# A change to a kernel

A Trainium2 kernel in raw Bass. Each change is traced through the code before it is run; then its result is given, and at the end why.

## The inputs

The reference program's inputs, by name, type and shape:

~~~text
L0_attn_x: float32 [16, 512, 128]
L0_attn_Wq: float32 [128, 128]
L0_attn_bq: float32 [128]
L0_attn_Wkd: float32 [128, 64]
L0_attn_bkd: float32 [64]
L0_attn_Wku: float32 [32, 256]
L0_attn_bku: float32 [256]
L0_attn_Wo: float32 [128, 128]
L0_attn_bo: float32 [128]
L0_ffn_w_gate: int32 [384, 128]
L0_ffn_w_up: int32 [384, 128]
L0_ffn_w_down: int32 [128, 384]
L1_attn_w_qkv: float32 [128, 384]
L1_attn_w_out: float32 [128, 128]
L1_attn_b_out: float32 [128]
L1_ffn_W_up: float32 [64, 1024]
L1_ffn_A_up: float32 [64, 64, 32]
L1_ffn_B_up: float32 [64, 64, 32]
L1_ffn_scale_up: float32 [1]
L1_ffn_bias_up: float32 [4096]
L1_ffn_W_down: float32 [64, 4096]
L1_ffn_A_down: float32 [64, 32, 64]
L1_ffn_B_down: float32 [64, 32, 64]
L1_ffn_scale_down: float32 [1]
L1_ffn_bias_down: float32 [1024]
~~~

## The kernel

This version passes the check below. Parts that the changes do not touch are left out, as marked.

~~~python
from contextlib import ExitStack
import numpy as np
import concourse.bass as bass
from concourse import mybir
F32 = mybir.dt.float32
BF16 = mybir.dt.bfloat16
I32 = mybir.dt.int32
U32 = mybir.dt.uint32
ALU = mybir.AluOpType
ACT = mybir.ActivationFunctionType
AX = mybir.AxisListType
P = 128
D = 128
RUN = 64
TOK = P * RUN
CH = 4
NCH = RUN // CH
HID = 384
HB = HID // P
EPS = 1e-5
BATCH, SEQ, HEADS, HD = 16, 512, 16, 8
# ... lines 22 to 31 left out
    def sb(self, name, shape, dt=F32):
        return self.stack.enter_context(self.nc.sbuf_tensor(f"{self.name}_{name}", shape, dt))
# ... lines 34 to 44 left out
    def link(ins):
        n[0] += 1
        ins.then_inc(sem, 1)
        eng.wait_ge(sem, n[0])
    return link
def pass_waits(eng, sem):
    eng.sem_inc(sem, 1)
def setup(nc, keep, a):
    with Stage(nc, "setup") as st:
# ... lines 54 to 84 left out
        def _(dve):
            dve.wait_ge(loaded_w, 48)
            for n in ("gate", "up", "down"):
                nc.vector.tensor_scalar(deq[n][:, :, :].rearrange("p h d -> p (h d)"), raw[n][:, :],
                                        1.0 / 127.0, None, ALU.mult).then_inc(dequantized, 1)
# ... lines 90 to 100 left out
def layer_norm_stats(nc, keep, name):
    x, mean, rstd = keep["x"], keep["mean"], keep["rstd"]
    with Stage(nc, name) as st:
# ... lines 104 to 108 left out
        def _(dve):
# ... lines 110 to 124 left out
            nc.vector.tensor_tensor(var[:, :], var[:, :], diff[:, :], ALU.add).then_inc(var_ready, 1)
# ... lines 126 to 134 left out
def ffn(nc, keep, name):
    x, ident = keep["x"], keep["ident"]
    with Stage(nc, name) as st:
# ... lines 138 to 140 left out
        hT = [st.sb(f"hT{k}", [P, HB, CH * P]) for k in range(2)]
        turn_ps, down_ps = st.ps("turn", [P, CH, P]), st.ps("downp", [P, CH, D])
# ... lines 143 to 145 left out
        silu_ready, h_ready, down_ready, added = (st.sem(n) for n in ("silu_ready", "h_ready", "down_ready", "added"))
        block = st.block()
        @block.vector
        def _(dve):
# ... lines 150 to 155 left out
            def hidden(c, k, ring=True):
                if ring:
                    dve.wait_ge(down_ready, c - 1)
                for h in range(HB):
                    dve.wait_ge(silu_ready, c * HB + h + 1)
                    nc.vector.tensor_tensor(hT[k][:, h, :], silu[h][:, :], up_ps[h][:, :], ALU.mult)\
                      .then_inc(h_ready, 1)
            def add(c):
                dve.wait_ge(down_ready, c + 1)
                xs = x[:, bass.ds(c * CH, CH), :]
                nc.vector.scalar_tensor_tensor(out=xs, in0=down_ps[:, :, :], scalar=0.5, in1=xs,
                                               op0=ALU.mult, op1=ALU.add).then_inc(added, 1)
# ... lines 168 to 188 left out
        def _(pe):
# ... lines 190 to 196 left out
            def gate_up(c, k, ring=True):
                pe.wait_ge(xnT_ready, c + 1)
                for h in range(HB):
                    if ring:
                        pe.wait_ge(h_ready, (c - 1) * HB + h + 1)
# ... lines 202 to 204 left out
            def down(c, k, ring=True):
                pe.wait_ge(h_ready, (c + 1) * HB)
# ... lines 207 to 233 left out
        def _(act):
            def copy_turned(c, k, ring=True):
# ... lines 236 to 238 left out
                nc.scalar.copy(xnT[k][:, :], turn_ps[:, :, :].rearrange("p a b -> p (a b)")).then_inc(xnT_ready, 1)
            def gates(c, ring=True):
                for h in range(HB):
                    act.wait_ge(gated, c * HB + h + 1)
                    if ring:
                        act.wait_ge(h_ready, (c - 1) * HB + h + 1)
# ... lines 245 to 267 left out
def mla_project(nc, keep, a, st0, name):
    x, ident = keep["x"], keep["ident"]
    xnT, q_dram, k_dram, v_dram = st0
    with Stage(nc, name + "t") as st:
        xn = [st.sb(f"xn{k}", [P, CH, D]) for k in range(2)]
        turn_ps = [st.ps(f"turn{k}", [P, CH, P]) for k in range(2)]
        xn_ready, turned, copied = (st.sem(n) for n in ("xn_ready", "turned", "copied"))
# ... lines 275 to 290 left out
        def _(pe):
            def turn(c, k, ring=True):
                pe.wait_ge(xn_ready, c + 1)
                if ring:
                    pe.wait_ge(copied, c - 1)
# ... lines 296 to 304 left out
        def _(act):
            with act.Fori(0, NCH // 2) as j:
                for k in range(2):
                    c = 2 * j + k
                    act.wait_ge(turned, c + 1)
                    nc.scalar.copy(xnT_runs[:, :, bass.ds(c * CH, CH)].rearrange("d p t -> d t p"),
                                   turn_ps[k][:, :, :]).then_inc(copied, 1)
            act.wait_ge(copied, NCH)
    with Stage(nc, name + "p") as st:
# ... lines 314 to 320 left out
        part = [[st.sb(f"{n}part{k}", [P, 3, SEQ], BF16) for k in range(2)] for n in "qk"]
# ... lines 322 to 338 left out
        def _(sp):
# ... lines 340 to 347 left out
            def store(b, k, first):
                for n, (dram, order) in enumerate(((q_dram, Q_PART), (k_dram, K_PART))):
                    sp.wait_ge(part3, 2 * b + n + 1)
                    for s in range(SLOTS):
                        sp.dma_start(dram[:, 16 * s:16 * s + 16, bass.ds(b * SEQ, SEQ)],
                                     part[n][k][:, order[s], :]).then_inc(parts_stored[k], 16)
# ... lines 354 to 360 left out
        def _(pool):
# ... lines 362 to 367 left out
            def split(b, k, first):
                for n in range(2):
# ... lines 370 to 372 left out
                    nc.gpsimd.tensor_tensor(rest1[n][k][:, :], whole[n][k][:, :], part[n][k][:, 0, :],
                                            ALU.subtract).then_inc(left1, 1)
                for n in range(2):
                    pool.wait_ge(part2, 2 * b + n + 1)
                    nc.gpsimd.tensor_tensor(rest2[n][k][:, :], rest1[n][k][:, :], part[n][k][:, 1, :],
                                            ALU.subtract).then_inc(left2, 1)
            batches(pool, split)
        @block.scalar
        def _(act):
            def evacuate(b, k, first):
# ... lines 383 to 388 left out
                for n, (ps, mm) in enumerate(((q_ps, q_mm), (k_ps, k_mm))):
# ... lines 390 to 392 left out
                    if n == 0:
                        nc.scalar.activation(whole[n][k][:, :], ps[:, :], ACT.Identity, bias=bq[:, 0:1],
                                             scale=HD ** -0.5).then_inc(whole_ready, 1)
# ... lines 396 to 401 left out
        def _(dve):
            dve.wait_ge(wloaded, 96)
            nc.vector.tensor_scalar(bq[:, :], bq[:, :], HD ** -0.5, None, ALU.mult).then_inc(scaled, 1)
            def work(b, k, first):
# ... lines 406 to 410 left out
                for n in range(2):
# ... lines 412 to 414 left out
                    nc.vector.tensor_copy(part[n][k][:, 0, :], whole[n][k][:, :]).then_inc(part1, 1)
# ... lines 416 to 419 left out
                for n in range(2):
                    dve.wait_ge(left1, 2 * b + n + 1)
                    nc.vector.tensor_copy(part[n][k][:, 1, :], rest1[n][k][:, :]).then_inc(part2, 1)
                for n in range(2):
                    dve.wait_ge(left2, 2 * b + n + 1)
                    nc.vector.tensor_copy(part[n][k][:, 2, :], rest2[n][k][:, :]).then_inc(part3, 1)
# ... lines 426 to 457 left out
def mla_attend(nc, keep, a, st0, name):
    ident, identb = keep["ident"], keep["identb"]
    xnT, q_dram, k_dram, v_dram = st0
    with Stage(nc, name) as st:
# ... lines 462 to 481 left out
        cleared, consts = st.sem("cleared"), st.sem("consts")
# ... lines 483 to 488 left out
        link_sem, mstack_ready, m_turned, m_ready = (st.sem(n) for n in ("link", "mstack_ready", "m_turned", "m_ready"))
# ... lines 490 to 505 left out
        def _(sp):
            sp.wait_ge(cleared, 4)
            def load(i, k):
# ... lines 509 to 520 left out
                if g == 2:
                    if there(i, k - 8):
                        sp.wait_ge(v_ready, 2 * i + par - 1)
                        pass_waits(sp, sp_passed)
# ... lines 525 to 571 left out
        def _(dve):
# ... lines 573 to 589 left out
            def split_max(i, k):
# ... lines 591 to 593 left out
                top, rest, parts = mx[k % 2], mrest[k % 2], mstack[k % 2]
# ... lines 595 to 605 left out
                nc.vector.tensor_copy(parts[:, :, :, 2], rest[:, :, :]).then_inc(mstack_ready, 1)
            def divide(i, k):
# ... lines 608 to 616 left out
                nc.vector.tensor_tensor(
                    out_tok[:, :, g * 32:g * 32 + 32].rearrange("p b (h c) -> p b h c", h=4), raw[:, :, :, 0:HD],
                    recip[:, :, :].unsqueeze(3).broadcast_to([P, NKB, 4, HD]), ALU.mult).then_inc(tok_ready, 1)
            dve.wait_ge(consts, 7)
# ... lines 621 to 626 left out
        def _(pool):
# ... lines 628 to 632 left out
            for k in range(2):
                nc.gpsimd.memset(v_aug[k][:, :, :, :], 0.0).then_inc(consts, 1)
                nc.gpsimd.memset(mstack[k][:, :, :, :], 0.0).then_inc(consts, 1)
            nc.gpsimd.memset(mask_q[:, :], 0.0).then_inc(consts, 1)
            nc.gpsimd.memset(mask_k[:, :], 0.0).then_inc(consts, 1)
            pool.wait_ge(consts, 6)
            nc.gpsimd.affine_select(out=mask_q[:, :], in_=mask_q[:, :], compare_op=ALU.is_ge, fill=NEG, base=0,
                                    pattern=[[-1, P]], channel_multiplier=1).then_inc(consts, 1)
            nc.gpsimd.affine_select(out=mask_k[:, :], in_=mask_k[:, :], compare_op=ALU.is_ge, fill=NEG, base=0,
                                    pattern=[[1, P]], channel_multiplier=-1).then_inc(consts, 1)
            for k in range(2):
                nc.gpsimd.memset(v_aug[k][:, :, :, HD:HD + 1], 1.0).then_inc(consts, 1)
            pool.wait_ge(heads_ready, 1)
            def keys(i, k):
# ... lines 647 to 650 left out
                if there(i, k - 8):
                    pool.wait_ge(score_mm, (s - 7) * NEX)
                    pass_waits(pool, pool_passed)
# ... lines 654 to 658 left out
                if g == 2:
                    pool.wait_ge(v_loaded[par], 16 * (i + 1))
                    if there(i, k - 8):
                        pool.wait_ge(values_mm, 8 * i + 4 * par - 4)
                        pass_waits(pool, pool_passed)
# ... lines 664 to 666 left out
            pool.wait_ge(consts, 10)
            steps(pool, keys)
            pool.wait_ge(bo_loaded, 16)
            nc.gpsimd.tensor_tensor(keep["x"][:, :, :], keep["x"][:, :, :],
                                    bo[:, :].unsqueeze(1).broadcast_to([P, RUN, D]), ALU.add).then_inc(x_biased, 1)
            pool.wait_ge(x_biased, 1)
        @block.tensor
        def _(pe):
            pe.wait_ge(consts, 10)
# ... lines 676 to 784 left out
def mla_output(nc, keep, a, st0, name):
    x, outT = keep["x"], st0[0]
    with Stage(nc, name) as st:
# ... lines 788 to 805 left out
        def _(dve):
            for c in range(NCH):
                dve.wait_ge(projected, c + 1)
                xs = x[:, c * CH:(c + 1) * CH, :]
                nc.vector.tensor_tensor(xs, xs, out_ps[c % 4][:, :, :], ALU.add).then_inc(added, 1)
            dve.wait_ge(added, NCH)
def mla(nc, keep, a, name):
    with ExitStack() as ctx:
        xnT = ctx.enter_context(nc.sbuf_tensor(f"{name}_xnT", [P, TOK], F32))
# ... lines 815 to 821 left out
E = 64
TOKS = 8
NS = RUN // TOKS
UI, UO = 32, 64
TAB = UI * UO
HALF = P // 2
MOE_TABLES = ("A_up", "B_up", "A_down", "B_down")
def moe_tables(nc, keep, a, tab, name):
    ident = keep["ident"]
    with Stage(nc, name) as st:
        raw = [st.sb(f"raw{k}", [P, TAB]) for k in range(2)]
# ... lines 833 to 839 stand in the diff
        zeroed, scaled, consts = st.sem("zeroed"), st.sem("scaled"), st.sem("consts")
        block = st.block()
        @block.sync
        def _(sp):
            sp.dma_start(router_up[:, :, :], a["L1_ffn_W_up"].rearrange("e (t d) -> e t d", t=TOKS)).then_inc(loaded_r, 16)
            for h in range(2):
                sp.dma_start(router_down[:, :, h, :], a["L1_ffn_W_down"].rearrange("e (h o p) -> e h o p", h=2, p=UO)[:, h])\
                  .then_inc(loaded_r, 16)
                sp.dma_start(bias_rows[:, h, :], a["L1_ffn_bias_up"].rearrange("(o p) -> o p", p=UO)).then_inc(loaded_r, 16)
            sp.dma_start(tab["bias_down"][:, :], a["L1_ffn_bias_down"].partition_broadcast(P)).then_inc(loaded_r, 16)
            sp.dma_start(tab["scale_up"][:, :], a["L1_ffn_scale_up"].partition_broadcast(P)).then_inc(loaded_r, 16)
            sp.dma_start(tab["scale_down"][:, :], a["L1_ffn_scale_down"].partition_broadcast(P)).then_inc(loaded_r, 16)
        @block.scalar
        def _(act):
            for n, w in enumerate(MOE_TABLES):
                if n >= 2:
                    act.wait_ge(split_done, n - 1)
                for h in range(2):
                    act.dma_start(raw[n % 2][h * HALF:(h + 1) * HALF, :],
                                  a["L1_ffn_" + w].rearrange("e o i -> e (o i)")).then_inc(loaded[n % 2], 16)
            for n in range(6):
                act.wait_ge(turned, n + 1)
# ... lines 862 to 868 stand in the diff
            act.wait_ge(copied, 6)
        @block.tensor
        def _(pe):
            pe.wait_ge(loaded_r, 8 * 16)
            for t in range(TOKS):
                mm = nc.tensor.transpose(turn_ps[0][:, t, :], router_up[:, t, :], ident[0:E, 0:E])
            mm.then_inc(turned, 1)
            nc.tensor.transpose(turn_ps[1][:, 0, :], bias_rows[:, :, :].rearrange("o h p -> o (h p)"),
                                ident[0:UO, 0:UO]).then_inc(turned, 1)
            for n in range(4):
                pe.wait_ge(copied, n + 1)
                for t in range(TOKS):
                    mm = nc.tensor.transpose(turn_ps[n % 2][:, t, :], router_down[:, n * TOKS + t, :, :].rearrange("e h p -> e (h p)"),
                                             ident[0:E, 0:E])
                mm.then_inc(turned, 1)
        @block.gpsimd
        def _(pool):
            nc.gpsimd.iota(tab["expert_no"][:, :, :], pattern=[[0, 2], [1, E]], base=0, channel_multiplier=0,
                           allow_small_or_imprecise_dtypes=True).then_inc(consts, 1)
            for n in ("spread", "pick_half", "pick0", "pick1"):
                nc.gpsimd.memset(tab[n][:, :], 0.0).then_inc(zeroed, 1)
            nc.gpsimd.memset(tab["euler"][:, :], float(np.e)).then_inc(zeroed, 1)
            pool.wait_ge(zeroed, 5)
            for b in range(2):
                nc.gpsimd.affine_select(out=tab["spread"][:, :], in_=tab["spread"][:, :], compare_op=ALU.not_equal,
                                        fill=1.0, base=-HALF * b, pattern=[[-1, HALF]], channel_multiplier=1)\
                  .then_inc(consts, 1)
                pool.wait_ge(consts, 2 + b)
        @block.vector
        def _(dve):
            link = chained(dve, link_sem)
            dve.wait_ge(zeroed, 5)
            for h in range(2):
                rows = slice(h * HALF, (h + 1) * HALF)
                link(nc.vector.memset(tab["pick_half"][rows, rows], 1.0))
                link(nc.vector.memset(tab["pick0"][rows, h * HALF:h * HALF + 32], 1.0))
                link(nc.vector.memset(tab["pick1"][rows, h * HALF + 32:(h + 1) * HALF], 1.0))
            dve.wait_ge(loaded_r, 8 * 16)
            link(nc.vector.tensor_scalar(tab["bias_down"][:, :], tab["bias_down"][:, :], 0.5, None, ALU.mult))
            link(nc.vector.tensor_scalar(tab["scale_down"][:, :], tab["scale_down"][:, :], 0.5, None, ALU.mult))
            for n, w in enumerate(MOE_TABLES):
                dve.wait_ge(loaded[n % 2], 32 * (n // 2 + 1))
                r, left, mid = raw[n % 2], rest[n % 2], second[n % 2]
                two, third = tab[w], tab[w + "3"]
                link(nc.vector.tensor_copy(two[:, :], r[:, :]))
                link(nc.vector.tensor_tensor(left[:, :], r[:, :], two[:, :], ALU.subtract))
                link(nc.vector.tensor_copy(mid[:, :], left[:, :]))
                link(nc.vector.tensor_copy(two[HALF:P, :], mid[HALF:P, :]))
                link(nc.vector.tensor_tensor(left[0:HALF, :], left[0:HALF, :], mid[0:HALF, :], ALU.subtract))
# ... lines 918 to 923 stand in the diff
        xn = st.sb("xn", [P, TOKS, D])
        xnT = st.sb("xnT", [P, TOKS, P])
        xsT = st.sb("xsT", [P, 32, 2, UI])
        Bu, Au = st.sb("Bu", [P, 32, UO]), st.sb("Au", [P, 32, UO])
        Zu = st.sb("Zu", [P, 32, UO])
        hT = [st.sb(f"hT{k}", [P, 2, 32, UO]) for k in range(2)]
        hR = st.sb("hR", [P, UI, P])
        Bd = st.sb("Bd", [P, 2, 32, 2, 32])
        Ad = st.sb("Ad", [P, 2, 32, 2, 32])
        ytok = xnT[:, :, :].rearrange("p t n -> p (t n)")
        lgT = st.sb("lgT", [P, P])
        lg, top, topi = st.sb("lg", [P, E]), st.sb("top", [P, 8]), st.sb("topi", [P, 8], U32)
        chosen, gap, ratio, den = st.sb("chosen", [P, 2]), st.sb("gap", [P, 1]), st.sb("ratio", [P, 1]), st.sb("den", [P, 1])
        prob = st.sb("prob", [P, 2])
        onehot = [st.sb(f"onehot{k}", [P, 2 * E], BF16) for k in range(2)]
        spreadp = st.sb("spreadp", [P, 2, HALF])
        ohTu = st.sb("ohTu", [P, 2, 2, 2, 32], BF16)
        ohTd = st.sb("ohTd", [P, 2, P], BF16)
        probu, probd = st.sb("probu", [P, HALF]), st.sb("probd", [P, 2, HALF])
        gat_ps = [st.ps(f"gat{k}", [P, 512]) for k in range(2)]
        z_ps = [st.ps(f"z{k}", [P, 8, UO]) for k in range(2)]
        y_ps = st.ps("y", [P, 32, 32])
# ... lines 946 to 952 stand in the diff
        y_flat = y_ps[:, :, :].rearrange("p a b -> p (a b)")
        h_ps = [y_flat[:, b * 512:(b + 1) * 512].rearrange("p (n o) -> p n o", n=8) for b in range(2)]
        def turns(eng, one):
            one(-1, 1)
# ... lines 957 to 964 left out
        def has(s, d):
            return not isinstance(s, int) or 0 <= s + d < NS
        def before(s, j, up):
            if not isinstance(s, int) or 0 < s < NS:
                return 2 * up * s - up + j
            return j if s == 0 else 2 * up * NS - 2 * up + j
        def uses(s, j):
            if isinstance(s, int) and s == -1:
                return j - 2
            return 5 * s + 1 + j - (3 if isinstance(s, int) and s == NS else 0)
        def routing(s, down):
            if isinstance(s, int) and s == -1:
                return 0
            if isinstance(s, int) and s == NS:
# ... lines 979 to 981 left out
        def _(pe):
            def gather(s, j):
                if j < 16:
                    m, w, q = j // 8, "BA"[j // 4 % 2], j % 4
                    if j % 4 == 0 and m == 0:
                        pe.wait_ge(S["free0"], uses(s - 1, 4) + 1)
                else:
                    w, m, q = "BA"[(j - 16) // 8], (j - 16) // 4 % 2, j % 4
                    if j == 16:
                        pe.wait_ge(S["free0"], uses(s, 1) + 1)
                n = before(s, j, 16)
                if j >= 2 or not isinstance(s, int) or s > 0:
                    pe.wait_ge(S["gat_read"], n - 1)
                out = gat_ps[j % 2]
                if j < 16:
                    lhs = ohTu[:, m, :, :, :].rearrange("e h k n -> e (h k n)")
                    for c, t in enumerate((w + "_up", w + "_up3")):
                        mm = nc.tensor.matmul(out[:, :], lhs, tab[t][:, q * 512:(q + 1) * 512], start=(c == 0), stop=(c == 1))
                else:
                    k, half = q // 2, q % 2
                    for c, t in enumerate((w + "_down", w + "_down3")):
                        cols = tab[t][:, :].rearrange("e (p b j) -> e p b j", b=2, j=32)
                        for h in range(2):
                            for b in range(2):
                                n0 = 64 * h + 32 * m
                                mm = nc.tensor.matmul(out[64 * h + 32 * b:64 * h + 32 * b + 32, :],
                                                      ohTd[:, k, n0:n0 + 32], cols[:, half * 16:half * 16 + 16, b, :],
                                                      start=(c == 0), stop=(c == 1))
                mm.then_inc(S["gat_mm"], 1)
            def z_free(s, j):
                if j % 8 >= 2 or not isinstance(s, int) or s > 0:
                    pe.wait_ge(S["z_read"], before(s, j, 8) - 1)
            def up_right(s, m, u):
                if u == 0:
                    pe.wait_ge(S["gat_read"], before(s, 8 * m + 4, 16))
                    pe.wait_ge(S["xsT_ready"], 8 * s + 4 * m + 4)
                z_free(s, 4 * m + u)
                pass_waits(pe, S["pe_passed"])
# ... lines 1020 to 1024 left out
                mm.then_inc(S["z_mm"], 1)
            def up_left(s, m, u):
                if u == 0:
                    pe.wait_ge(S["gat_read"], before(s, 8 * m + 8, 16))
                    pe.wait_ge(S["z_read"], before(s, 4 * m + 4, 8))
                if m == 0 and u < 2:
# ... lines 1031 to 1043 stand in the diff
                    pe.wait_ge(S["gat_read"], before(s, 20 + 4 * m, 16))
                    pe.wait_ge(S["h_ready"], 8 * s)
                z_free(s, 8 + 4 * m + u)
                pass_waits(pe, S["pe_passed"])
                for n in range(8 * u, 8 * u + 8):
                    for h in range(2):
                        rows = slice(64 * h, 64 * h + 64)
                        mm = nc.tensor.matmul(z_ps[u % 2][rows, n % 8, :], hT[k][rows, m, n, :],
                                              Bd[rows, m, n, :, :].rearrange("p k c -> p (k c)"), start=True, stop=True)
                mm.then_inc(S["z_mm"], 1)
            def down_left(s, u):
                if u == 0:
# ... lines 1056 to 1062 stand in the diff
                        for m in range(2):
                            rows, g = slice(64 * h, 64 * h + 64), 2 * h + m
                            for k in range(2):
                                mm = nc.tensor.matmul(y_ps[32 * g:32 * g + 32, n, :], Ad[rows, m, n, k, :],
                                                      Bd[rows, m, n, k, :], start=(k == 0), stop=(k == 1))
                if u == 7:
                    mm.then_inc(S["y_mm"], 1)
            def router(s, down, t0, t1):
                use, steps = (0, UI) if down else (3, TOKS)
                if t0 == 0:
                    if down:
                        pe.wait_ge(S["hR_ready"], s)
# ... lines 1075 to 1078 left out
                for t in range(t0, t1):
                    half = slice(64 * (t % 2), 64 * (t % 2) + 64)
                    if down:
                        lhs, rhs = tab["router_downT"][:, t, :], hR[:, t, :]
                    else:
                        lhs, rhs = tab["router_upT"][:, t, :], xnT[:, t, :]
                    mm = nc.tensor.matmul(misc[0][half, 0:P], lhs, rhs, start=(t < 2), stop=(t >= (UI if down else TOKS) - 2))
                if t1 == steps:
                    mm.then_inc(S["log_mm"], 1)
            def logits(s, down):
# ... lines 1089 to 1091 left out
                nc.tensor.matmul(misc[1][:, 0:E], lgT[:, :], tab["spread"][:, :], start=True, stop=True).then_inc(S["logits"], 1)
            def choices(s, down):
# ... lines 1094 to 1100 left out
                if down:
                    mm = nc.tensor.matmul(misc[1][:, 0:P], tab["pick_half"][:, :], spreadp[:, :, :].rearrange("p k c -> p (k c)"),
                                          start=True, stop=True)
                else:
                    for k in range(2):
                        mm = nc.tensor.matmul(misc[1][:, 0:HALF], tab[f"pick{k}"][:, :], spreadp[:, k, :],
                                              start=(k == 0), stop=(k == 1))
                mm.then_inc(S["spread_mm"], 1)
            def turn_x(s):
                pe.wait_ge(S["xn_ready"], s + 2)
                for b in range(2):
                    if not (isinstance(s, int) and s == -1):
# ... lines 1113 to 1116 left out
            def turn(s, k):
                up, down, nxt = has(s, 0), has(s, -1), has(s, 1)
                if up:
                    for u in range(4):
                        up_right(s, 0, u)
                        gather(s, 4 + u)
# ... lines 1123 to 1126 left out
                if up:
                    for u in range(4):
                        up_left(s, 0, u)
                        gather(s, 8 + u)
                    for u in range(4):
                        up_right(s, 1, u)
                        gather(s, 12 + u)
# ... lines 1134 to 1137 left out
                if nxt:
                    turn_x(s)
                for u in range(4):
                    if up:
                        up_left(s, 1, u)
                    if down:
                        gather(s, 16 + u)
                if nxt:
                    router(s, False, 0, TOKS)
                for u in range(4):
                    if down:
                        down_right(s, 0, u, 1 - k)
                        gather(s, 20 + u)
                    if nxt and u == 0:
                        logits(s, False)
                for u in range(4):
# ... lines 1154 to 1171 stand in the diff
        @block.vector
        def _(dve):
            def norm(s):
                if not (isinstance(s, int) and s == -1):
                    dve.wait_ge(S["turned_x"], 2 * s + 2)
                    dve.wait_ge(S["xsT_ready"], 8 * s + 8)
                for t in range(TOKS):
                    ins = normalize(nc, keep, xn[:, t, :], s * TOKS + TOKS + t)
                ins.then_inc(S["xn_ready"], 1)
            def square(s, u):
                m, h, k = u // 4, u // 2 % 2, u % 2
                if u == 0:
                    dve.wait_ge(S["xn_ready"], s + 1)
                src, dst = 64 * h + 32 * m, 64 * h + 32 * k
                nc.vector.transpose(xsT[dst:dst + 32, :, k, :].rearrange("j n i -> j i n"),
                                    xn[src:src + 32, :, :].rearrange("n t (c j) -> n (t c) j", j=32))\
                  .then_inc(S["xsT_ready"], 1)
            def placed(s, j):
                dve.wait_ge(S["gat_mm"], before(s, j, 16) + 1)
                src = gat_ps[j % 2][:, :].rearrange("n (c j) -> n c j", j=32)
# ... lines 1192 to 1194 left out
                else:
                    t, m, q = (j - 16) // 8, (j - 16) // 4 % 2, j % 4
                    if j % 8 == 0 and not (isinstance(s, int) and s == 1):
# ... lines 1198 to 1200 left out
                nc.vector.transpose(out, src).then_inc(S["gat_read"], 1)
            def weigh_up(s, m, u):
                dve.wait_ge(S["z_mm"], before(s, 4 * m + u, 8) + 1)
                if u == 0 and m == 0:
                    dve.wait_ge(S["free1"], uses(s - 1, 4) + 1)
                c = 32 * m + 8 * u
# ... lines 1207 to 1219 stand in the diff
                    dve.wait_ge(S["free1"], uses(s, 1) + 1)
                c = 32 * m + 8 * u
                nc.vector.tensor_tensor(Bd[:, m, 8 * u:8 * u + 8, :, :],
                                        z_ps[u % 2][:, :, :].rearrange("p n (k c) -> p n k c", k=2),
                                        probd[:, :, c:c + 8].rearrange("p k n -> p n k").unsqueeze(3)
                                        .broadcast_to([P, 8, 2, 32]), ALU.mult).then_inc(S["z_read"], 1)
            def route(s, down, part):
                r = routing(s, down)
                LINKS = 7
                def link(n, ins):
                    ins.then_inc(S["link"], 1)
                def linked(n):
                    dve.wait_ge(S["link"], r * LINKS + n)
                if part == 0:
                    dve.wait_ge(S["logits"], r + 1)
                    nc.vector.tensor_copy(lg[:, :], misc[1][:, 0:E]).then_inc(S["free1"], 1)
                    dve.wait_ge(S["free1"], uses(s, 0 if down else 3) + 1)
                    pass_waits(dve, S["dve_passed"])
                    link(1, nc.vector.max(out=top[:, :], in_=lg[:, :]))
                    linked(1)
                    nc.vector.tensor_tensor(gap[:, :], top[:, 1:2], top[:, 0:1], ALU.subtract).then_inc(S["pow_in"], 1)
                    link(2, nc.vector.max_index(out=topi[:, :], in_max=top[:, :], in_values=lg[:, :]))
                elif part == 1:
                    linked(2)
                    link(3, nc.vector.tensor_copy(chosen[:, :], topi[:, 0:2]))
                    dve.wait_ge(S["pow_done"], r + 1)
                    link(4, nc.vector.tensor_scalar(den[:, :], ratio[:, :], 1.0, None, ALU.add))
                elif part == 2:
                    if not (isinstance(s, int) and s == -1):
                        dve.wait_ge(S["oh_turned"], r)
                    linked(4)
                    for k in range(2):
                        ins = nc.vector.tensor_scalar(onehot[k][:, :], tab["expert_no"][:, :, :].rearrange("p a e -> p (a e)"),
                                                      chosen[:, k:k + 1], None, ALU.is_equal)
                    ins.then_inc(S["one_ready"], 1)
                    link(5, nc.vector.reciprocal(prob[:, 0:1], den[:, :]))
                else:
                    if not (isinstance(s, int) and s == -1):
# ... lines 1258 to 1266 stand in the diff
                nc.vector.transpose(ytok.rearrange("n (o p) -> n p o", p=32),
                                    y_ps[:, :, :].rearrange("o n p -> o p n")).then_inc(S["y_read"], 1)
            def add(s):
# ... lines 1270 to 1277 stand in the diff
                    if up:
                        weigh_up(s, 0, u)
                        placed(s, 4 + u)
                    if ended and u == 1:
                        turn_back(s - 1)
                    if ended and u == 3:
# ... lines 1284 to 1290 stand in the diff
                    if up:
                        square(s, 4 + u)
                if nxt:
                    norm(s)
                if up:
# ... lines 1296 to 1325 stand in the diff
            turns(dve, turn)
            turn_back(NS)
            add(NS)
            dve.wait_ge(S["x_done"], NS)
        @block.gpsimd
        def _(pool):
            def turn(s, k):
                if has(s, 0):
                    pool.wait_ge(S["xn_ready"], s + 1)
                    xs = x[:, bass.ds(s * TOKS, TOKS), :].rearrange("p t d -> p (t d)")
                    nc.gpsimd.tensor_tensor(xs, xs, tab["bias_down"][:, :], ALU.add).then_inc(S["x_biased"], 1)
                for down in (True, False):
                    if has(s, -1 if down else 1):
                        r = routing(s, down)
                        pool.wait_ge(S["pow_in"], r + 1)
                        nc.gpsimd.tensor_tensor(ratio[:, :], tab["euler"][:, :], gap[:, :], ALU.pow).then_inc(S["pow_done"], 1)
            turns(pool, turn)
        @block.scalar
        def _(act):
            def copy_logits(s, down):
                act.wait_ge(S["log_mm"], routing(s, down) + 1)
                if not (isinstance(s, int) and s == -1):
                    act.wait_ge(S["logits"], routing(s, down))
                nc.scalar.copy(lgT[:, :], misc[0][:, 0:P]).then_inc(S["free0"], 1)
            def copy_choices(s, down):
                r = routing(s, down)
                act.wait_ge(S["oh_turned"], r + 1)
                turned = misc[0][:, :].bitcast(BF16)[:, 0:2 * P]
                if down:
                    nc.scalar.copy(ohTd[:, :, :], turned.rearrange("e (k n) -> e k n", k=2)).then_inc(S["free0"], 1)
                else:
                    if has(s, 0):
                        act.wait_ge(S["gat_mm"], before(s, 16, 16))
                    for k in range(2):
                        ins = nc.scalar.copy(ohTu[:, :, :, k, :].rearrange("e m h n -> e h m n"),
                                             turned[:, k * P:(k + 1) * P].rearrange("e (h m n) -> e h m n", h=2, m=2))
                    ins.then_inc(S["free0"], 1)
                act.wait_ge(S["spread_mm"], r + 1)
                if down:
                    nc.scalar.copy(probd[:, :, :], misc[1][:, 0:P].rearrange("p (k c) -> p k c", k=2)).then_inc(S["free1"], 1)
                else:
                    if has(s, 0):
# ... lines 1368 to 1376 stand in the diff
                for b in range(2):
                    act.wait_ge(S["turned_x"], 2 * s + 3 + b)
                    nc.scalar.copy(xnT[:, 4 * b:4 * b + 4, :].rearrange("p t n -> p (t n)"), misc[b][:, :])\
                      .then_inc(S[f"free{b}"], 1)
            def for_router(s, k):
                act.wait_ge(S["h_ready"], 8 * s + 8)
                if has(s, -1):
                    act.wait_ge(S["log_mm"], routing(s, True) + 1)
                for h in range(2):
                    for o in range(2):
                        ins = nc.scalar.copy(
                            hR[64 * o:64 * o + 64, :, 64 * h:64 * h + 64],
                            hT[k][64 * h:64 * h + 64, :, :, 32 * o:32 * o + 32].rearrange("p m n o -> p o (m n)"))
                ins.then_inc(S["hR_ready"], 1)
            def turn(s, k):
                up, down, nxt = has(s, 0), has(s, -1), has(s, 1)
                if down:
                    copy_logits(s, True)
                    copy_choices(s, True)
                if up:
                    for u in range(4):
                        gelu(s, 0, u, k)
                if nxt:
                    copy_turned(s)
                if up:
                    for u in range(4):
                        gelu(s, 1, u, k)
                if nxt:
                    copy_logits(s, False)
                if up:
                    for_router(s, k)
                if nxt:
                    copy_choices(s, False)
            turns(act, turn)
WR = 8
# ... lines 1412 to 1414 left out
def window(nc, keep, a, name):
    x, ident = keep["x"], keep["ident"]
    with Stage(nc, name) as st:
        wqkv, wo = st.sb("wqkv", [P, 3, D]), st.sb("wo", [P, D])
        bias = st.sb("bias", [P, D])
# ... lines 1420 to 1442 left out
        S = {n: st.sem(n) for n in names}
# ... lines 1444 to 1454 left out
        def first(c):
            return isinstance(c, int) and c == 0
# ... lines 1457 to 1465 left out
        def _(sp):
            sp.dma_start(wqkv[:, :, :].rearrange("p a d -> p (a d)"), a["L1_attn_w_qkv"]).then_inc(S["loaded"], 16)
            sp.dma_start(wo[:, :], a["L1_attn_w_out"]).then_inc(S["loaded"], 16)
            sp.dma_start(bias[:, :], a["L1_attn_b_out"].partition_broadcast(P)).then_inc(S["loaded"], 16)
# ... lines 1470 to 1534 left out
        def _(act):
            def move(c, j, out, src=None, n=None):
                n = fill(c, j) if n is None else n
                act.wait_ge(S["filled"], n + 1)
                nc.scalar.copy(out, bank[(3 + j) % 4][:, :, :] if src is None else src).then_inc(S["moved"], 1)
# ... lines 1540 to 1561 left out
            def attend(c):
                t0, t1 = rows(c)
                lanes = slice(t0 * HEADS, t1 * HEADS)
                for w in range(2):
                    act.wait_ge(S["dif_ready"], 2 * c + w + 1)
                    nc.scalar.activation(pr[:, w, :, lanes], pr[:, w, :, lanes], ACT.Exp, scale=WSCALE).then_inc(S["exp_done"], 1)
# ... lines 1568 to 1613 left out
        def _(dve):
            def edges():
                for n, at in enumerate((0, 7)):
                    nc.vector.tensor_reduce(inner[n][:, :], ident[:, at:P:8], AX.X, ALU.add).then_inc(S["masks"], 1)
                    dve.wait_ge(S["masks"], 3 * n + 1)
                    nc.vector.tensor_scalar(count[n][:, :], inner[n][:, :], -1.0, 2.0, ALU.mult, ALU.add).then_inc(S["masks"], 1)
                    nc.vector.tensor_scalar(inner[n][:, :], inner[n][:, :], -1.0, 1.0, ALU.mult, ALU.add).then_inc(S["masks"], 1)
# ... lines 1621 to 1639 left out
                def link(v, ins):
                    ins.then_inc(S["link"], 1)
                    dve.wait_ge(S["link"], link_value(c, v))
# ... lines 1643 to 1679 left out
            def add_bias(c):
                t0, t1 = rows(c)
                parts = [(t0, t1, 2.0)]
                if first(c):
                    parts = [(2, 4, count[0][:, 0:1]), (4, WR, 2.0)]
                if last(c):
                    parts = [(0, 2, count[1][:, 0:1])]
                for s0, s1, times in parts:
                    xs = x[:, bass.ds(c * WR - 2 + s0, s1 - s0), :]
                    ins = nc.vector.scalar_tensor_tensor(out=xs, in0=bias[:, :].unsqueeze(1).broadcast_to([P, s1 - s0, D]),
                                                         scalar=times, in1=xs, op0=ALU.mult, op1=ALU.add)
                ins.then_inc(S["biased"], 1)
            def add(c):
# ... lines 1693 to 1695 left out
                xs = x[:, bass.ds(c * WR - 2 + t0, t1 - t0), :]
                nc.vector.tensor_tensor(xs, xs, out_ps[:, t0:t1, :], ALU.add).then_inc(S["added"], 1)
# ... lines 1698 to 1702 left out
            def turn(c, k):
                if not isinstance(c, int) or c + 1 < WCH:
                    norm(c + 1)
                if not isinstance(c, int) or c >= 0:
                    scores(c)
                    def between():
                        add_bias(c)
                        if not first(c):
                            add(c - 1)
# ... lines 1712 to 1714 left out
            add(WCH)
# ... lines 1716 to 1724 left out
def macaron(nc, a, out, stages=range(6)):
# ... lines 1726 to 1728 left out
    with ExitStack() as ctx:
# ... lines 1730 to 1732 left out
        with ExitStack() as first:
# ... lines 1734 to 1739 left out
            if 1 in stages:
                layer_norm_stats(nc, keep, "ln1")
                mla(nc, keep, a, "mla")
            if 2 in stages:
                layer_norm_stats(nc, keep, "ln2")
# ... lines 1745 to 1751 stand in the diff
        if 3 in stages or 5 in stages:
            moe_tables(nc, keep, a, tab, "tables")
        if 3 in stages:
            layer_norm_stats(nc, keep, "ln3")
            moe(nc, keep, tab, "moe0")
# ... lines 1757 to 1759 left out
        if 5 in stages:
            layer_norm_stats(nc, keep, "ln5")
            moe(nc, keep, tab, "moe1")
# ... lines 1763 to 1781 left out
~~~

## The check

Each version is built for the chip and then run in the instruction-level simulator with its race detector on. The run must end, and the outputs must be finite and agree with the reference within bounds. A version can fail by a data race, a semaphore race, a deadlock, NaN or inf, wrong values, a read of memory that it has not written, or a refusal by the build. The simulator fills memory that was never written with NaN and refuses most reads of bytes that still belong to an earlier tile.

## Change 1, to the kernel above

~~~diff
--- before.py
+++ after.py
@@ -833,7 +833,7 @@
         rest = [st.sb(f"rest{k}", [P, TAB]) for k in range(2)]
         second = [st.sb(f"second{k}", [P, TAB], BF16) for k in range(2)]
         router_up, router_down = st.sb("router_up", [E, TOKS, P]), st.sb("router_down", [E, UI, 2, UO])
-        bias_rows = st.sb("bias_rows", [UO, 2, UO])
+        bias_rows, bias_left = st.sb("bias_rows", [UO, 2, UO]), st.sb("bias_left", [P, 2, UO])
         turn_ps = [st.ps(f"turn{k}", [P, TOKS, E]) for k in range(2)]
         loaded, loaded_r = [st.sem(f"loaded{k}") for k in range(2)], st.sem("loaded_r")
         link_sem, split_done, turned, copied = st.sem("link"), st.sem("split_done"), st.sem("turned"), st.sem("copied")
@@ -862,7 +862,7 @@
                 if n == 0:
                     out, src = tab["router_upT"][:, :, :], turn_ps[0][:, :, :]
                 elif n == 1:
-                    out, src = tab["bias_upT"][:, :], turn_ps[1][:, 0, :]
+                    out, src = bias_left[:, 0, :], turn_ps[1][:, 0, :]
                 else:
                     out, src = tab["router_downT"][:, (n - 2) * TOKS:(n - 1) * TOKS, :], turn_ps[n % 2][:, :, :]
                 nc.scalar.copy(out, src).then_inc(copied, 1)
@@ -918,6 +918,19 @@
                 link(nc.vector.memset(third[HALF:P, :], 0.0))
                 link(nc.vector.tensor_copy(third[0:HALF, :], left[0:HALF, :]))
                 dve.sem_inc(split_done, 1)
+            dve.wait_ge(copied, 2)
+            bias, left = bias_left[:, 0, :], bias_left[:, 1, :]
+            parts = tab["bias_up"]
+            link(nc.vector.tensor_copy(parts[:, 0, :], bias))
+            link(nc.vector.tensor_tensor(left, bias, parts[:, 0, :], ALU.subtract))
+            link(nc.vector.tensor_copy(parts[:, 1, :], left))
+            link(nc.vector.tensor_copy(parts[HALF:P, 0, :], parts[HALF:P, 1, :]))
+            link(nc.vector.tensor_tensor(left, left, parts[:, 1, :], ALU.subtract))
+            link(nc.vector.tensor_copy(parts[0:HALF, 1, :], left[0:HALF]))
+            link(nc.vector.memset(parts[HALF:P, 1, :], 0.0))
+            dve.wait_ge(consts, 3)
+            for h in range(2):
+                link(nc.vector.tensor_copy(tab["both"][:, h * HALF:(h + 1) * HALF], tab["spread"][:, :]))
 def moe(nc, keep, tab, name):
     x, ident, identb = keep["x"], keep["ident"], keep["identb"]
     with Stage(nc, name) as st:
@@ -946,7 +959,7 @@
         misc = [st.ps(f"misc{k}", [P, 512]) for k in range(2)]
         names = ("xn_ready", "turned_x", "log_mm", "logits", "one_ready", "pow_in", "pow_done",
                  "probs_ready", "oh_turned", "spread_mm", "free0", "free1", "gat_mm",
-                 "gat_read", "z_mm", "z_read", "h_mm", "h_raw", "h_ready", "hR_ready", "pe_passed", "dve_passed",
+                 "gat_read", "z_mm", "z_read", "h_mm", "h_ready", "hR_ready", "pe_passed", "dve_passed",
                  "xsT_ready", "y_mm", "y_read", "x_done", "link", "zeroed", "x_biased")
         S = {n: st.sem(n) for n in names}
         block = st.block()
@@ -1031,13 +1044,15 @@
                     if not isinstance(s, int) or s > 1:
                         pe.wait_ge(S["y_read"], s - 1)
                 if 4 * m + u >= 2 or not isinstance(s, int) or s > 0:
-                    pe.wait_ge(S["h_raw"], 8 * s + 4 * m + u - 1)
-                pass_waits(pe, S["pe_passed"])
+                    pe.wait_ge(S["h_ready"], 8 * s + 4 * m + u - 1)
+                for part in range(2):
+                    nc.tensor.matmul(h_ps[u % 2], tab["both"][:, :], tab["bias_up"][:, part, :].unsqueeze(1)
+                                     .broadcast_to([P, 8, UO]), start=(part == 0), stop=False)
                 for n in range(8 * u, 8 * u + 8):
                     for h in range(2):
                         rows = slice(64 * h, 64 * h + 64)
                         mm = nc.tensor.matmul(h_ps[u % 2][rows, n % 8, :], Zu[rows, n, :], Au[rows, n, :],
-                                              start=True, stop=True)
+                                              start=False, stop=(n == 8 * u + 7))
                 mm.then_inc(S["h_mm"], 1)
             def down_right(s, m, u, k):
                 if u == 0:
@@ -1056,7 +1071,7 @@
                     pe.wait_ge(S["gat_read"], before(s, 32, 16))
                     pe.wait_ge(S["z_read"], before(s, 16, 8))
                     if has(s, 0):
-                        pe.wait_ge(S["h_raw"], 8 * s + 8)
+                        pe.wait_ge(S["h_ready"], 8 * s + 8)
                     pass_waits(pe, S["pe_passed"])
                 for n in range(4 * u, 4 * u + 4):
                     for h in range(2):
@@ -1154,18 +1169,18 @@
                     if down:
                         down_right(s, 1, u, 1 - k)
                         gather(s, 24 + u)
-                    if nxt and u == 2:
+                for u in range(4):
+                    if down:
+                        gather(s, 28 + u)
+                    if nxt and u == 1:
                         choices(s, False)
-                if down:
-                    for u in range(4):
-                        gather(s, 28 + u)
                 if up:
                     router(s + 1, True, 0, UI // 2)
                 for u in range(8):
-                    if nxt and u < 4:
-                        gather(s + 1, u)
                     if down:
                         down_left(s, u)
+                    if nxt and u % 2:
+                        gather(s + 1, u // 2)
                     if up:
                         router(s + 1, True, UI // 2 + 2 * u, UI // 2 + 2 * u + 2)
             turns(pe, turn)
@@ -1207,13 +1222,6 @@
                 nc.vector.tensor_tensor(Zu[:, 8 * u:8 * u + 8, :], z_ps[u % 2][:, :, :],
                                         probu[:, c:c + 8].unsqueeze(2).broadcast_to([P, 8, UO]), ALU.mult)\
                   .then_inc(S["z_read"], 1)
-            def bias_up(s, m, u, k):
-                dve.wait_ge(S["h_mm"], 8 * s + 4 * m + u + 1)
-                if m == 0 and u == 0 and (not isinstance(s, int) or s > 1):
-                    dve.wait_ge(S["hR_ready"], s - 1)
-                nc.vector.scalar_tensor_tensor(out=hT[k][:, m, 8 * u:8 * u + 8, :], in0=h_ps[u % 2], scalar=tab["scale_up"][:, 0:1],
-                                               in1=tab["bias_upT"][:, :].unsqueeze(1).broadcast_to([P, 8, UO]),
-                                               op0=ALU.mult, op1=ALU.add).then_inc(S["h_raw"], 1)
             def weigh_down(s, m, u):
                 dve.wait_ge(S["z_mm"], before(s, 8 + 4 * m + u, 8) + 1)
                 if m == 0 and u == 0:
@@ -1258,9 +1266,10 @@
                         dve.wait_ge(S["spread_mm"], r)
                     linked(5)
                     link(6, nc.vector.tensor_tensor(prob[:, 1:2], ratio[:, :], prob[:, 0:1], ALU.mult))
-                    link(7, nc.vector.tensor_scalar(spreadp[:, 0, :], tab["spread"][:, :], prob[:, 0:1], None, ALU.mult))
+                    scale = tab["scale_down" if down else "scale_up"][:, 0:1]
+                    link(7, nc.vector.tensor_scalar(spreadp[:, 0, :], tab["spread"][:, :], prob[:, 0:1], scale, ALU.mult, ALU.mult))
                     linked(7)
-                    nc.vector.tensor_scalar(spreadp[:, 1, :], tab["spread"][:, :], prob[:, 1:2], None, ALU.mult)\
+                    nc.vector.tensor_scalar(spreadp[:, 1, :], tab["spread"][:, :], prob[:, 1:2], scale, ALU.mult, ALU.mult)\
                       .then_inc(S["probs_ready"], 1)
             def turn_back(s):
                 dve.wait_ge(S["y_mm"], s)
@@ -1270,8 +1279,7 @@
                 dve.wait_ge(S["y_read"], s)
                 dve.wait_ge(S["x_biased"], s)
                 xs = x[:, bass.ds(s * TOKS - TOKS, TOKS), :].rearrange("p t d -> p (t d)")
-                nc.vector.scalar_tensor_tensor(out=xs, in0=ytok, scalar=tab["scale_down"][:, 0:1], in1=xs,
-                                               op0=ALU.mult, op1=ALU.add).then_inc(S["x_done"], 1)
+                nc.vector.tensor_tensor(xs, xs, ytok, ALU.add).then_inc(S["x_done"], 1)
             def turn(s, k):
                 up, down, nxt, ended = has(s, 0), has(s, -1), has(s, 1), has(s, -2)
                 for u in range(4):
@@ -1284,7 +1292,6 @@
                         add(s - 1)
                 for u in range(4):
                     if up:
-                        bias_up(s, 0, u, k)
                         placed(s, 8 + u)
                     if down:
                         route(s, True, u)
@@ -1296,30 +1303,26 @@
                     for u in range(4):
                         weigh_up(s, 1, u)
                         placed(s, 12 + u)
-                for u in range(4):
-                    if up:
-                        bias_up(s, 1, u, k)
-                    if down:
+                if down:
+                    for u in range(4):
                         placed(s, 16 + u)
-                for u in range(4):
-                    if down:
+                    for u in range(4):
                         weigh_down(s, 0, u)
                         placed(s, 20 + u)
-                    if nxt:
-                        square(s + 1, u)
-                        if u >= 2:
-                            route(s, False, u - 2)
                 for u in range(4):
                     if down:
                         weigh_down(s, 1, u)
                         placed(s, 24 + u)
-                    if nxt and u < 2:
-                        route(s, False, u + 2)
-                if down:
-                    for u in range(4):
+                    if nxt and u > 0:
+                        route(s, False, u - 1)
+                for u in range(4):
+                    if down:
                         placed(s, 28 + u)
+                    if nxt and u == 0:
+                        route(s, False, 3)
                 if nxt:
                     for u in range(4):
+                        square(s + 1, u)
                         placed(s + 1, u)
             nc.vector.memset(xsT[:, :, :, :], 0.0).then_inc(S["zeroed"], 1)
             dve.wait_ge(S["zeroed"], 1)
@@ -1368,9 +1371,10 @@
                         act.wait_ge(S["z_read"], before(s, 8, 8))
                     nc.scalar.copy(probu[:, :], misc[1][:, 0:HALF]).then_inc(S["free1"], 1)
             def gelu(s, m, u, k):
-                act.wait_ge(S["h_raw"], 8 * s + 4 * m + u + 1)
-                hs = hT[k][:, m, 8 * u:8 * u + 8, :]
-                nc.scalar.activation(hs, hs, ACT.Gelu).then_inc(S["h_ready"], 1)
+                if m == 0 and u == 0 and (not isinstance(s, int) or s > 1):
+                    act.wait_ge(S["hR_ready"], s - 1)
+                act.wait_ge(S["h_mm"], 8 * s + 4 * m + u + 1)
+                nc.scalar.activation(hT[k][:, m, 8 * u:8 * u + 8, :], h_ps[u % 2], ACT.Gelu).then_inc(S["h_ready"], 1)
             def copy_turned(s):
                 if has(s, -2):
                     act.wait_ge(S["x_done"], s - 1)
@@ -1745,7 +1749,8 @@
                 ffn(nc, keep, "ffn1")
         tab = allocate(ctx, {
             **{w: ([P, TAB], BF16) for w in MOE_TABLES}, **{w + "3": ([P, TAB], BF16) for w in MOE_TABLES},
-            "router_upT": ([P, TOKS, E], F32), "router_downT": ([P, UI, E], F32), "bias_upT": ([P, UO], F32),
+            "router_upT": ([P, TOKS, E], F32), "router_downT": ([P, UI, E], F32), "bias_up": ([P, 2, UO], BF16),
+            "both": ([P, P], BF16),
             "bias_down": ([P, TOKS * D], F32), "scale_up": ([P, 1], F32), "scale_down": ([P, 1], F32),
             "expert_no": ([P, 2, E], F32), "spread": ([P, HALF], F32), "pick_half": ([P, P], F32),
             "pick0": ([P, P], F32), "pick1": ([P, P], F32), "euler": ([P, 1], F32)})
~~~

### Trace

1. Hunks in order.
- Tables: `bias_left` [P,2,64] fp32 is added. The ACT copy n=1 now writes `bias_left[:, 0, :]`.
- Tables, DVE: after `copied` >= 2, a bf16 split of the bias goes into `tab["bias_up"]`. After `consts` >= 3, `tab["both"]` gets two copies of `spread`.
- `h_raw` leaves the semaphore names.
- `up_left`: waits on `h_ready`, drops `pass_waits`, adds two bf16 bias matmuls into `h_ps[u % 2]`, and uses start=False afterwards.
- `down_left`: waits on `h_ready` 8s+8.
- PE turn: `choices(s, False)` moves to the 28 loop, and the gathers of s+1 move to odd u.
- DVE: `bias_up` is removed, the scales fold into `spreadp`, `add` becomes a plain add, and `square(s+1)` and `route(s, False)` move.
- ACT: `gelu` reads `h_ps` and waits on `hR_ready` and `h_mm`.
- `allocate`: `bias_upT` goes, `bias_up` and `both` come.

2. Is the bias table right? `copied` >= 2 is reached only after ACT copies n=0 and n=1, and n=1 writes `bias_left[:, 0, :]`. Part 0 is bf16(b), and left = b - part 0. Part 1 is bf16(left). The upper half of part 0 takes that second term, left loses it, the lower half of part 1 takes the third term, and its upper half is zeroed. `both` is 1 at p = c mod 64, so column c sums rows c mod 64 and c mod 64 + 64. The sum is first + second, then third + 0. `bias_rows` holds the same bias for both h, so both halves carry equal values. Every step is wrapped in `link`, which waits. `consts` totals three increments (iota and two selects), so >= 3 means `spread` is complete.

3. Does accumulation in `h_ps` hold? Part 0 writes 128 partitions x 8 x 64 = 512 fp32 columns, one bank, with start=True. By the Trainium skill's "PSUM — Partial Sum Buffer", that clears the bank's bits on all four quadrants and overwrites. Part 1 and the 16 fp32 matmuls have start=False and add. Each bank gets one start per use, so no partial sum is lost. `stop` only on n = 8u+7 is harmless on the chip, since that page says `last_mm` has no observable effect. Whether the builder objects is not shown.

4. Are the scales equivalent? `probu` multiplies `Zu`, which enters the product with `Au` linearly, and the bias is added outside it. `probd` multiplies `Bd` once. Both pointer scalars are fp32 [P,1], so they share a dtype. The values agree.

5. Space in the MoE stage. xn, xnT 8192; xsT, Bu, Au, Zu 32768; hT 32768; hR, Bd, Ad 49152; the small tiles about 3700: roughly 126600. The tables come to about 49700 before and 49900 after. x is 32768, and the identities and statistics perhaps 1300. That is near 210600 against about 212,800. The full `keep` list is left out, so this is only an estimate; growth is 256 bytes.

6. The ring on `h_ps`. Use number i = 8s+4m+u overwrites the bank of use i-2. `up_left` waits `h_ready` >= 8s+4m+u-1, which is i-1, so gelu number i-2 is complete. The write-after-read is covered. But the release moved from DVE (`bias_up` incremented `h_raw`) to ACT (`gelu` increments `h_ready`). Can ACT always reach that gelu while PE stands in `up_left`?

7. ACT's order in `turn(s, k)` is printed whole and unchanged: if down, `copy_logits(s, True)`, then `copy_choices(s, True)`; only then `gelu(s, 0, u, k)`. `copy_choices` waits `oh_turned` >= r+1 and then `spread_mm` >= r+1. Those come from PE's `choices(s, True)`, which needs `onehot` (`one_ready`, route part 2) and `spreadp` (`probs_ready`, route part 3).

8. Run s = -1 and s = 0. At s = -1 `up` is false. At s = 0, `has(0, -1)` is false, so ACT goes directly to gelu. `up_left(0, 0, 2)` waits `h_ready` >= 1, which gelu(0,0,0) supplies after `h_mm` 1. Turn 0 goes through here.

9. Run s = 1, where up and down are both true. PE loop: `up_left(s, 0, u)` then `gather(s, 8 + u)`.
- u=0 waits `h_ready` >= 7 and u=1 waits >= 8; both come from turn 0.
- gather(1,8) and gather(1,9) are then issued.
- u=2 waits `h_ready` >= 8+0+2-1 = 9. The ninth increment is gelu(1,0,0), which ACT issues only after `copy_choices(1, True)`.

10. What does `copy_choices(1, True)` need from DVE? The DVE loop is `placed(s, 8 + u)` and then `route(s, True, u)`. Part 2, which increments `one_ready`, follows `placed(1, 10)`. That one waits `gat_mm` >= before(1,10,16)+1 = 32-16+10+1 = 27. Counting gathers: turn -1 issues 4, turn 0 issues 12+4 (none for down), making 20; turn 1 issues j = 4..9, making 26. The 27th is gather(1,10), which PE issues after `up_left(1, 0, 2)`. DVE therefore stops at `placed(1, 10)`.

11. Could an unseen line break the cycle? The call of `choices(s, True)` and its waits are left out. Wherever PE calls it, its `spreadp` operand for this routing is written in route part 3, after `placed(1, 11)`. If the call sat before the `up_left` loop and waited for those values, the passing kernel would itself hang, so it belongs after that loop, in lines 1134 to 1137. Can an earlier routing satisfy the count? Turns -1 and 0 each do one non-down choice, two in all, and DVE part 2 waits `oh_turned` >= r as the number already finished. So r = 2 and ACT needs the third, which is turn 1's own. No earlier increment serves.

12. Why was it free before? `h_raw` came from `bias_up(s, 0, u, k)` on DVE, which ran just ahead of `placed(s, 8 + u)` and waited only on `h_mm` (and `hR_ready` s-1). PE never depended on ACT's gelu within that loop. The new edge closes the loop: PE `h_ready` 9, ACT `oh_turned`, PE choices / DVE `one_ready`, DVE `gat_mm` 27, PE gather(1,10).

13. The other places, briefly. `down_left` waits `h_ready` 8s+8 before writing `y_ps` over `h_ps`, which is right for the alias. `gelu` rewrites `hT[k]` after `h_mm` 8s+1, behind the earlier `down_right` matmuls on PE, and after `hR_ready` s-1. `choices(s, False)` at u=1 follows gather 28, while DVE part 3 follows `placed(s, 28)`, so that move does not cycle. The dropped `pass_waits` affects the waits gathered before a bf16 matmul on constants; its effect cannot be told from the printed lines.

14. Weighing: the wait cycle at s = 1 holds on every schedule, since each engine's queue is in order, and nothing found earlier produces wrong data. The forecast is a deadlock in the first MoE turn that has both an up part and a down part.

Verdict before the run: it deadlocks (chance of passing: 6 in 100).

### Result

The version deadlocked.

~~~text
DeadlockException: Deadlock detected!
simulate(): machine quiescent with 54 timeline(s) still parked — deadlock:
  core 0 I-14633: parked on SemWait { wait: SyncWait { sync_type: semaphore, id: 127, ant_name: Some("moe0_gat_mm"), wait_mode: sem_ge_imm, wait_value: Some(27), wait_reg: None }, receive_overhead_ns: 7 }
  core 0 I-16033: parked on SemWait { wait: SyncWait { sync_type: semaphore, id: 130, ant_name: Some("moe0_pow_in"), wait_mode: sem_ge_imm, wait_value: Some(4), wait_reg: None }, receive_overhead_ns: 35 }
  core 0 I-16153: parked on SemWait { wait: SyncWait { sync_type: semaphore, id: 133, ant_name: Some("moe0_oh_turned"), wait_mode: sem_ge_imm, wait_value: Some(3), wait_reg: None }, receive_overhead_ns: 8 }
[cut]
~~~

## Trying a fix

Steps 9 to 12 found it. `moe0_gat_mm` 27 is DVE in `placed(1, 10)`, `moe0_oh_turned` 3 is ACT in `copy_choices(1, True)`, and `moe0_pow_in` 4 is Pool awaiting the next routing. The cut part hides PE, likely at `h_ready` 9. ACT's gelus must precede the choice copies.

~~~diff
--- before.py
+++ after.py
@@ -1397,8 +1397,9 @@
                 if down:
                     copy_logits(s, True)
-                    copy_choices(s, True)
                 if up:
                     for u in range(4):
                         gelu(s, 0, u, k)
+                if down:
+                    copy_choices(s, True)
                 if nxt:
                     copy_turned(s)
~~~

The four gelus need only `h_mm`, so PE reaches gather(s, 11), DVE finishes the down routing, and `copy_choices` follows. `copy_logits` stays first, and the order of `free0` and `free1` increments is unchanged. In the second half, `gelu(s, 1, 0)` waits behind `copy_turned`, whose transposes PE issues earlier. No space is added. The risk left is in the unprinted waits, or a race or wrong values in later turns that the deadlock hid. Chance of passing: 85 in 100.

The patched version passed the check.

The run confirms that the deadlock is gone and that no race or wrong value hid behind it in the check; the patched version was not run on a chip. The patch is a cure. It gives up the chance to copy the down choices before `gelu(s, 0, 2)` and `gelu(s, 0, 3)`; by the printed waits, and with `choices(s, True)` in the left-out lines where step 11 puts it, only the first two gelus had to move. "The four gelus need only `h_mm`" is false: from s = 2 on, the first also waits `hR_ready` >= s - 1.

## Why change 1 failed

The rule comes from the code: a semaphore wait blocks its engine's later work, so a cycle of waits never ends. Before the change `bias_up` on DVE released the bank through `h_raw`, so the same ACT order was harmless.

A chip would hang too (not run): the waits form the same cycle, and the Trainium skill's PSUM page ("PSUM — Partial Sum Buffer") makes the ScalarE and VectorE queues strict FIFO and has MATMULs start and complete in program order.

The trace in hindsight. The forecast was right, and by the real cause. Steps 9 to 11 decided it and hold, and steps 7 and 12 explain why the unchanged ACT order became fatal.

Step 11 placed `choices(s, True)` in left-out lines, by the sound argument that `spreadp` is not written until after `placed(1, 11)`. Step 5 rested on an incomplete `keep` list, and steps 3 and 13 left open the builder's view of `stop` and the dropped `pass_waits`. The patched version keeps the new tiles, the `stop` flags and the dropped `pass_waits`, and passes, which settles them for this check. The trace named no second fault, and the run showed none.

To carry over. When the release of a buffer moves from one engine to another, walk the new releasing engine's queue up to that instruction, and check that none of its earlier waits depends, directly or through another engine, on work that the waiting engine issues only after the buffer is released.
